# A change to a kernel

A Trainium2 kernel in raw Bass. Each change is traced through the code before it is run; then its result is given, and at the end why.

## The inputs

The reference program's inputs, by name, type and shape:

~~~text
x: float32 [128, 128, 384]
adj: bool [128, 128, 128]
L0_gnn_Wq: float32 [384, 384]
L0_gnn_bq: float32 [384]
L0_gnn_Wk: float32 [384, 384]
L0_gnn_bk: float32 [384]
L0_gnn_Wv: float32 [384, 384]
L0_gnn_bv: float32 [384]
L0_gnn_Wf: float32 [384, 384]
L0_gnn_bf: float32 [384]
L1_gnn_Wq: float32 [384, 384]
L1_gnn_bq: float32 [384]
L1_gnn_Wk: float32 [384, 384]
L1_gnn_bk: float32 [384]
L1_gnn_Wv: float32 [384, 384]
L1_gnn_bv: float32 [384]
L1_gnn_Wf: float32 [384, 384]
L1_gnn_bf: float32 [384]
~~~

## The kernel

This version passes the check below. Parts that the changes do not touch are left out, as marked.

~~~python
from contextlib import ExitStack
import numpy as np
import concourse.bass as bass
from concourse import mybir
F32 = mybir.dt.float32
F16 = mybir.dt.float16
U8 = mybir.dt.uint8
I32 = mybir.dt.int32
ALU = mybir.AluOpType
ACT = mybir.ActivationFunctionType
AX_X = mybir.AxisListType.X
P = 128
EPS = 1e-5
NEG = 9000000000000000.0
LAYERS = 2
def build(nc, x, adj, layers, out):
    GRAPHS, NODES, H = x.shape
    HEADS = 6
    DH = H // HEADS
    KT = H // P
    PER = 4
    TOK = PER * NODES
    GROUPS = GRAPHS // PER
    PAIRS = HEADS // 2
    assert NODES == P and GROUPS % 2 == 0
    HS = 4.0
    PROJ_TOP = 2.0 ** 12
    OUT_TOP = 2.0 ** 8
    LEAST = 2.0 ** -20
    FIRST, LAST = -1, LAYERS * GROUPS
    AHEAD = 4
    LOOP_AT = 6
    X_BUFFERS = 7
    BODY = 2 * X_BUFFERS
    ROUNDS = (LAST - AHEAD - 3 - LOOP_AT) // BODY
    CONSTS = 3
    CHUNKS = 2 * KT
    SQ = 32
    QUADS = P // SQ
    RUN = KT * SQ
    P_RUN = HEADS * SQ
    PIECES = (((0, 1), (2, 3, 4)), ((5, 6), (7, 8)), ((9, 10), (11, 12, 13)), ((14, 15), (16, 17)))
    QK_BANKS = 2
    def exists(t):
        return 0 <= t <= LAST - 1
    def unit_no(t):
        return min(t, LAST)
    def layer_of(t):
        return 0 if t < AHEAD else 1 if t >= LAST - AHEAD else (t - AHEAD + 1) % 2
    def group_of(t):
        if t < AHEAD:
            return t
        if t >= LAST - AHEAD:
            return t - LAST + GROUPS
        return (t - AHEAD) // 2 if layer_of(t) else (t + AHEAD - 1) // 2
    def first_layer_slot(group):
        return group if group < AHEAD else 2 * group - AHEAD + 1
    def chunks_done(i, part):
        return [p // KT for p in PIECES[i][part] if p % KT == KT - 1]
    def unit_count(t, m, each=1, plus=0):
        return each * unit_no(t) + plus + (m * (each * BODY) if m is not None else 0)
    def group_count(t, m, each=1, plus=0):
        return each * group_of(t) + plus + (m * (each * BODY // 2) if m is not None else 0)
    def adj_count(t, m):
        return 16 * (unit_no(t) // 2 + 1) + (m * (16 * BODY // 2) if m is not None else 0)
    def x_count(group, m):
        return 16 * (group // X_BUFFERS + 1) + (m * 16 if m is not None else 0)
    def wait(eng, sem, value):
        if isinstance(value, int) and value <= 0:
            return
        eng.wait_ge(sem, value)
    def wait_apart(eng, count, sem, value):
        if isinstance(value, int):
            wait(eng, sem, value)
            return
        eng.reg_mov(count, value)
        eng.wait_ge(consts_set, CONSTS)
        eng.wait_ge(sem, count)
    def graph_at(t, i, steps):
        return t + (i + steps) // PER, (i + steps) % PER
    def pair_at(t, i):
        return [graph_at(t, i, -4), graph_at(t, i, -3)] if i % 2 else []
    def over_slots(eng, slot):
        for t in range(FIRST, LOOP_AT):
            slot(t, None)
        with eng.Fori(0, ROUNDS) as m:
            for t in range(LOOP_AT, LOOP_AT + BODY):
                slot(t, m)
        for t in range(LOOP_AT + BODY * ROUNDS, LAST + 2):
            slot(t, None)
    with ExitStack() as ctx:
        def sb(name, shape, dt):
            return ctx.enter_context(nc.sbuf_tensor(name, shape, dt))
        def bank(name):
            return ctx.enter_context(nc.psum_tensor(name, [P, 512], F32))
        def sem(name):
            return ctx.enter_context(nc.semaphore(name))
        NAMES = ("q", "k", "v", "f")
        w_raw = [[sb(f"w{n}_raw{l}", [P, KT, H], F32) for n in NAMES] for l in range(LAYERS)]
        w_hi = [[sb(f"w{n}_hi{l}", [P, KT, H], F16) for n in NAMES] for l in range(LAYERS)]
# ... lines 101 to 104 left out
        out_bias = [sb(f"out_bias{l}", [P, H], F32) for l in range(LAYERS)]
        ones = sb("ones", [P, P], F32)
        ident = sb("ident", [P, P], F32)
        minus_half = sb("minus_half", [P, 1], F32)
        largest = sb("largest", [P, 6], F32)
        largest_all = sb("largest_all", [P, 6], F32)
        peak = sb("peak", [6, 1], F32)
        peaks = sb("peaks", [6, 6], F32)
# ... lines 113 to 117 left out
        both = sb("both", [P, 2], F32)
        exp_scale = [sb(f"exp_scale{l}", [P, 1], F32) for l in range(LAYERS)]
        out_scale = [sb(f"out_scale{l}", [P, 1], F32) for l in range(LAYERS)]
# ... lines 121 to 138 left out
        h_dram = nc.dram_tensor("h_dram", (PER, QUADS, SQ, QUADS, RUN), F32, kind="Internal").ap()
        p_dram = nc.dram_tensor("p_dram", (PER, QUADS, SQ, QUADS, P_RUN), F32, kind="Internal").ap()
        ht_hi = [sb(f"ht_hi{b}", [P, KT, TOK], F16) for b in range(2)]
        ht_lo = [sb(f"ht_lo{b}", [P, KT, TOK], F16) for b in range(2)]
# ... lines 143 to 145 left out
        probs = [sb(f"probs{k}", [P, HEADS, NODES], F32) for k in range(2)]
# ... lines 147 to 149 left out
        row_rcp = [sb(f"row_rcp{k}", [P, HEADS], F32) for k in range(2)]
        ct_hi = [sb(f"ct_hi{k}", [P, KT, NODES], F16) for k in range(2)]
        ct_lo = [sb(f"ct_lo{k}", [P, KT, NODES], F16) for k in range(2)]
        ps_scores = [bank("ps_scores0"), bank("ps_scores1")]
        ps_ctx = [bank("ps_ctx0"), bank("ps_ctx1")]
        ps_out = bank("ps_out")
        ps_v = bank("ps_v")
        ps_qk = [bank(f"ps_qk{k}") for k in range(QK_BANKS)]
        CAST_ORDER = (2, 0, 1, 3)
        x_loaded = [[sem(f"x_loaded{b}_{i}") for i in range(PER)] for b in range(X_BUFFERS)]
        adj_loaded = [sem("adj_loaded0"), sem("adj_loaded1")]
        w_loaded = [[sem(f"w{n}_loaded{l}") for n in NAMES] for l in range(LAYERS)]
        b_loaded = [sem("b_loaded0"), sem("b_loaded1")]
        f_loaded = sem("f_loaded")
# ... lines 164 to 166 left out
        largest_found = sem("largest_found")
        largest_turned = sem("largest_turned")
        peaks_set = sem("peaks_set")
        largest_shared = sem("largest_shared")
        scales_set = sem("scales_set")
        w_hi_set = sem("w_hi_set")
        weights_set = sem("weights_set")
        v_bias_spread = sem("v_bias_spread")
        out_bias_summed = sem("out_bias_summed")
        out_bias_set = sem("out_bias_set")
        mask_set = sem("mask_set")
        stats_found = sem("stats_found")
# ... lines 179 to 190 left out
        v_set = sem("v_set")
# ... lines 192 to 195 left out
        masked = sem("masked")
# ... lines 197 to 204 left out
        ct_hi_set = sem("ct_hi_set")
        ct_set = sem("ct_set")
        out_summed = sem("out_summed")
        out_added = sem("out_added")
        stored = [sem(f"stored{i}") for i in range(PER)]
        def x_of(t):
            return x_tile[group_of(t) % X_BUFFERS]
        def out_bank(t, i):
            return ps_out if t < LAST - 2 else (ps_v, ps_qk[0])[i % 2]
        def moved_in_order(tile):
            return tile[:, :, :].rearrange("p a (c k) -> p c a k", c=KT)
        def in_order(view):
            return view.rearrange("p c (a k) -> p c a k", a=QUADS)
        def head_of(s):
            return 2 * (s % PAIRS) + s // PAIRS
        block = ctx.enter_context(nc.Block())
        @block.sync
        def _(sp):
# ... lines 223 to 245 left out
            def load_weight(l, j):
                sp.dma_start(w_raw[l][j][:, :, :], layers[l]["W" + NAMES[j]].rearrange("(c p) n -> p c n", p=P)
                             ).then_inc(w_loaded[l][j], 16)
            def load_out_bias(l):
                wait(sp, out_bias_summed, l)
                sp.dma_start(f_bias_raw[:, :], layers[l]["bf"].rearrange("(a n) -> a n", a=1)).then_inc(f_loaded, 16)
            def keep_blocks(t, i, blocked, blocks, dram, kept, back, m):
                wait_apart(sp, count, back[i], unit_count(t, m, 16 * QUADS))
                wait_apart(sp, count, blocked, unit_count(t, m, PER, i + 1))
                sp.dma_start(dram[i, :, :, :, :].rearrange("a r b n -> (a r) b n"), blocks[i % 2][:, :, :]
                             ).then_inc(kept[i], 16)
# ... lines 257 to 262 left out
            def store(t, i, m):
                graph = group_count(t, m, PER, i)
                if m is not None:
                    graph = sp.snap(graph)
                sp.wait_ge(out_added, unit_count(t, m, PER, i + 1))
                sp.dma_start(out[bass.ds(graph, 1), :, :].rearrange("b n d -> n (b d)"),
                             x_of(t)[:, i, :]).then_inc(stored[i], 16)
            def slot(t, m):
                for i in range(PER):
                    pu, pi = graph_at(t, i, -2)
                    hu, hi = graph_at(t, i, 9)
                    su, si = graph_at(t, i, -5)
                    if exists(pu):
                        keep_blocks(pu, pi, p_blocked, p_blocks, p_dram, p_kept, p_back, m)
                    if exists(hu):
                        keep_blocks(hu, hi, h_blocked, h_blocks, h_dram, h_kept, h_back, m)
                    if exists(su) and layer_of(su) == 1:
                        store(su, si, m)
                    if i == 0 and exists(t + 2):
                        load_adj(t + 2, m)
                    if (t, i) == (-1, 0):
                        load_weight(1, 0)
                    if (t, i) == (-1, 1):
                        load_weight(1, 1)
                    if exists(t + 4) and layer_of(t + 4) == 0:
                        load_x(t + 4, i, m)
                    if exists(pu):
                        bring_back(pu, pi, p_dram, p_moved, p_kept, p_back, ctx_summed, m)
                    if exists(hu):
                        bring_back(hu, hi, h_dram, h_moved, h_kept, h_back, ht_set, m)
# ... lines 293 to 321 left out
        def _(pool):
# ... lines 323 to 334 left out
            def add_out_bias(t, i, m):
                l = layer_of(t)
                xs = x_of(t)[:, i, :]
                pool.wait_ge(h_ready, unit_count(t, m, PER, i + 1))
                if unit_no(t) <= AHEAD and i == 0:
                    pool.wait_ge(out_bias_set, l + 1)
                nc.gpsimd.tensor_tensor(xs, xs, out_bias[l][:, :], ALU.add).then_inc(res_ready, 1)
            def negate_max(t, i, m):
                wait_apart(pool, count, exp_done, unit_count(t, m, PER, i - 1))
                wait_apart(pool, count, masked, unit_count(t, m, PER, i + 1))
                nc.gpsimd.tensor_scalar(exp_bias[i % 2][:, :], row_max[i % 2][:, :], exp_scale[layer_of(t)][:, :],
                                        -1.0, ALU.mult, ALU.mult).then_inc(bias_ready, 1)
            def scale_probs(t, i, m):
                pool.wait_ge(rcp_ready, unit_count(t, m, PER, i + 1))
                nc.gpsimd.tensor_tensor(probs[i % 2][:, :, :], probs[i % 2][:, :, :],
                                        row_rcp[i % 2][:, :].rearrange("p (a o) -> p a o", o=1)
                                        .to_broadcast([P, HEADS, NODES]), ALU.mult).then_inc(probs_ready, 1)
            def h_lo(t, i, m):
                b, rows = unit_no(t) % 2, slice(i * NODES, (i + 1) * NODES)
                pool.wait_ge(ht_hi_set, unit_count(t, m, PER, i + 1))
                nc.gpsimd.tensor_tensor(in_order(ht_lo[b][:, :, rows]), moved_in_order(h_moved[i % 2]),
                                        in_order(ht_hi[b][:, :, rows]), ALU.subtract).then_inc(ht_set, 1)
            def slot(t, m):
                for i in range(PER):
                    nu, ni = graph_at(t, i, 10)
                    hu, hi = graph_at(t, i, 8)
                    pu, pi = graph_at(t, i, -1)
                    if exists(nu):
                        norm(nu, ni, m)
                    if exists(t + 1):
                        add_out_bias(t + 1, i, m)
                    if exists(pu):
                        scale_probs(pu, pi, m)
                    if exists(t):
                        negate_max(t, i, m)
                    if exists(hu):
                        h_lo(hu, hi, m)
            nc.gpsimd.memset(minus_half[:, :], -0.5).then_inc(consts_set, 1)
            nc.gpsimd.memset(ones[:, :], 1.0).then_inc(consts_set, 1)
            nc.gpsimd.memset(ident[:, :], 0.0).then_inc(consts_set, 1)
            pool.wait_ge(consts_set, CONSTS)
            nc.gpsimd.affine_select(out=ident[:, :], in_=ident[:, :], compare_op=ALU.not_equal, fill=1.0,
# ... lines 377 to 385 left out
        def _(pe):
            def turn_largest(l):
                pe.wait_ge(largest_found, 5 * (l + 1))
                wait(pe, scales_set, l)
                pe.transpose(ps_out[0:6, 0:P], largest[:, :], ident[:, :]).then_inc(largest_turned, 1)
            def share_largest(l):
                pe.wait_ge(peaks_set, l + 1)
                pe.matmul(ps_out[:, 0:6], ones[0:6, :], peaks[:, :], start=True, stop=True).then_inc(largest_shared, 1)
            def sum_out_bias(l):
                pe.wait_ge(v_bias_spread, l + 1)
                pe.wait_ge(w_loaded[l][3], 16)
                pe.wait_ge(f_loaded, 16 * (l + 1))
                wait(pe, out_bias_set, l)
                acc = ps_ctx[0][:, 0:H]
                for c in range(KT):
                    pe.matmul(acc, v_bias_wide[:, c, :], w_raw[l][3][:, c, :], start=(c == 0), stop=False)
                pe.matmul(acc, ones[0:1, :], f_bias_raw[0:1, :], start=False, stop=True).then_inc(out_bias_summed, 1)
            def three(acc, a_hi, a_lo, b_hi, b_lo, first=True, last=True):
                pe.matmul(acc, a_hi, b_hi, start=first, stop=False)
                pe.matmul(acc, a_hi, b_lo, start=False, stop=False)
                return pe.matmul(acc, a_lo, b_hi, start=False, stop=last)
            def project_v(t, i, m):
                b, l = unit_no(t) % 2, layer_of(t)
                pe.wait_ge(ht_set, unit_count(t, m, PER, i + 1))
                if unit_no(t) <= AHEAD and i == 0:
                    pe.wait_ge(weights_set, 4 * l + CAST_ORDER.index(2) + 1)
                wait(pe, v_set, unit_count(t, m, PER, i))
                rows = slice(i * NODES, (i + 1) * NODES)
                for c in range(KT):
                    mm = three(ps_v[:, 0:H], ht_hi[b][:, c, rows], ht_lo[b][:, c, rows], w_hi[l][2][:, c, :],
                               w_lo[l][2][:, c, :], c == 0, c == KT - 1)
                mm.then_inc(v_projected, 1)
            def project_qk(t, piece, m):
                b, l = unit_no(t) % 2, layer_of(t)
                chunk, c = piece // KT, piece % KT
                if piece == 0:
                    pe.wait_ge(ht_set, unit_count(t, m, PER, PER))
                if c == 0 and chunk % KT == 0 and unit_no(t) <= AHEAD:
                    pe.wait_ge(weights_set, 4 * l + CAST_ORDER.index(chunk // KT) + 1)
                if c == 0:
                    wait(pe, qk_set, unit_count(t, m, CHUNKS, chunk - QK_BANKS + 1))
                which, cols = chunk // KT, slice((chunk % KT) * P, (chunk % KT + 1) * P)
                mm = three(ps_qk[chunk % QK_BANKS][:, :], w_hi[l][which][:, c, cols],
                           w_lo[l][which][:, c, cols], ht_hi[b][:, c, :], ht_lo[b][:, c, :], c == 0, c == KT - 1)
                if c == KT - 1:
                    mm.then_inc(qk_projected, 1)
            def apply_probs(t, i, m):
                b = unit_no(t) % 2
                if (t, i) == (0, 0):
                    pe.wait_ge(out_bias_set, LAYERS)
                wait(pe, ct_set, unit_count(t, m, PER, i - 1))
                pe.wait_ge(v_set, unit_count(t, m, PER, i + 1))
                pe.wait_ge(p_back[i], unit_count(t, m, 16 * QUADS, 16 * QUADS))
                turned = p_moved[i % 2][:, :, :].rearrange("p a (s k) -> p s a k", s=HEADS)
                for c in range(PAIRS):
                    for odd in range(2):
                        hd = 2 * c + odd
                        mm = pe.matmul(ps_ctx[i % 2][odd * DH:(odd + 1) * DH, c * P:(c + 1) * P],
                                       v[b][:, i, hd * DH:(hd + 1) * DH], turned[:, odd * PAIRS + c, :, :],
                                       start=True, stop=True)
                mm.then_inc(ctx_summed, 1)
            def score(t, i, m):
                b = unit_no(t) % 2
                if i == 0:
                    pe.wait_ge(qk_set, unit_count(t, m, CHUNKS, CHUNKS))
                wait(pe, masked, unit_count(t, m, PER, i))
                cols = slice(i * NODES, (i + 1) * NODES)
                for c in range(PAIRS):
                    for q, k, first, last in ((qk_hi, qk_hi, True, False), (qk_hi, qk_lo, False, False),
                                              (qk_lo, qk_hi, False, True)):
                        for odd in range(2):
                            rows = slice(odd * DH, (odd + 1) * DH)
                            mm = pe.matmul(ps_scores[odd][:, c * P:(c + 1) * P], q[b][rows, c, cols],
                                           k[b][rows, KT + c, cols], start=first, stop=last)
                mm.then_inc(scored, 1)
            def output(t, i, m):
                l = layer_of(t)
                if t < LAST - 2:
                    wait(pe, out_added, unit_count(t, m, PER, i))
                else:
                    wait(pe, out_added, unit_count(t, m, PER, i - 1))
                if (t, i) == (0, 0):
                    pe.wait_ge(scales_set, LAYERS)
                pe.wait_ge(ct_set, unit_count(t, m, PER, i + 1))
                if unit_no(t) <= AHEAD and i == 0:
                    pe.wait_ge(weights_set, 4 * l + CAST_ORDER.index(3) + 1)
                for c in range(KT):
                    mm = three(out_bank(t, i)[:, 0:H], ct_hi[i % 2][:, c, :], ct_lo[i % 2][:, c, :], w_hi[l][3][:, c, :],
                               w_lo[l][3][:, c, :], c == 0, c == KT - 1)
                mm.then_inc(out_summed, 1)
            def slot(t, m):
                for i in range(PER):
                    ou, oi = graph_at(t, i, -4)
                    if exists(t + 1):
                        project_v(t + 1, i, m)
                    if exists(t):
                        score(t, i, m)
                    for pu, pi in pair_at(t, i):
                        if exists(pu):
                            apply_probs(pu, pi, m)
                    if (t, i) == (0, 0):
                        sum_out_bias(1)
                    if exists(t + 1):
                        for piece in PIECES[i][0] + PIECES[i][1]:
                            project_qk(t + 1, piece, m)
                    if exists(ou):
                        output(ou, oi, m)
                    if (t, i) == (-1, 3):
                        turn_largest(1)
                    if (t, i) == (0, 0):
                        share_largest(1)
            pe.wait_ge(ident_set, 1)
            turn_largest(0)
            share_largest(0)
            sum_out_bias(0)
            over_slots(pe, slot)
        @block.scalar
        def _(act):
            def weights_hi(l, j):
                act.wait_ge(scales_set, l + 1)
                nc.scalar.activation(w_hi[l][j][:, :, :], w_raw[l][j][:, :, :], ACT.Copy,
                                     scale=w_scale[l][:, j:j + 1]).then_inc(w_hi_set, 1)
            def relu(t, i, m):
                wait(act, h_blocked, unit_count(t, m, PER, i - 1))
                act.wait_ge(norm_ready, unit_count(t, m, PER, i + 1))
                xs = x_of(t)[:, i, :]
                nc.scalar.activation(h[i % 2][:, :], xs, ACT.Relu, bias=shift[i % 2][:, :],
                                     scale=rstd[i % 2][:, :]).then_inc(h_ready, 1)
            def h_hi(t, i, m):
                b, rows = unit_no(t) % 2, slice(i * NODES, (i + 1) * NODES)
                if i == 0:
                    wait(act, qk_projected, unit_count(t - 2, m, CHUNKS, CHUNKS))
                act.wait_ge(h_back[i], unit_count(t, m, 16 * QUADS, 16 * QUADS))
                nc.scalar.activation(in_order(ht_hi[b][:, :, rows]), moved_in_order(h_moved[i % 2]), ACT.Copy
                                     ).then_inc(ht_hi_set, 1)
            def v_out(t, i, m):
                b = unit_no(t) % 2
                vu, vi = graph_at(t, i, -2 * PER)
                wait(act, ctx_summed, unit_count(vu, m, PER, vi + 1))
                act.wait_ge(v_projected, unit_count(t, m, PER, i + 1))
                nc.scalar.activation(v[b][:, i, :], ps_v[:, 0:H], ACT.Copy).then_inc(v_set, 1)
            def qk_hi_out(t, chunk, m):
                b = unit_no(t) % 2
                act.wait_ge(qk_projected, unit_count(t, m, CHUNKS, chunk + 1))
                nc.scalar.activation(qk_hi[b][:, chunk, :], ps_qk[chunk % QK_BANKS][:, :], ACT.Identity,
                                     bias=qk_bias[layer_of(t)][:, chunk // KT, chunk % KT:chunk % KT + 1]
                                     ).then_inc(qk_hi_set, 1)
            def ctx_hi(t, i, m):
                wait(act, out_summed, unit_count(t, m, PER, i - 1))
                act.wait_ge(ctx_summed, unit_count(t, m, PER, i + 1))
                nc.scalar.activation(ct_hi[i % 2][:, :, :], ps_ctx[i % 2][:, 0:H].rearrange("p (c k) -> p c k", c=KT),
                                     ACT.Copy).then_inc(ct_hi_set, 1)
            def exp(t, i, m):
                wait(act, rcp_ready, unit_count(t, m, PER, i - 1))
                act.wait_ge(bias_ready, unit_count(t, m, PER, i + 1))
                for s in range(HEADS):
                    ins = nc.scalar.activation(probs[i % 2][:, s, :], probs[i % 2][:, s, :], ACT.Exp,
                                               bias=exp_bias[i % 2][:, s:s + 1], scale=exp_scale[layer_of(t)][:, :],
                                               accum_out=row_sum[i % 2][:, s:s + 1])
                ins.then_inc(exp_done, 1)
            def make_mask(t, m):
                b, l = unit_no(t) % 2, layer_of(t)
                act.wait_ge(adj_loaded[b], adj_count(t, m))
                nc.scalar.activation(mask[b][:, :, :], adj_u8[b][:, :, :], ACT.Identity,
                                     bias=mask_shift[l][:, :], scale=mask_scale[l][:, :]).then_inc(mask_set, 1)
            def slot(t, m):
                for i in range(PER):
                    nu, ni = graph_at(t, i, 10)
                    pu, pi = graph_at(t, i, -1)
                    hu, hi = graph_at(t, i, 8)
                    if exists(pu):
                        exp(pu, pi, m)
                    if exists(t + 1):
                        v_out(t + 1, i, m)
                    if t == 1:
                        weights_hi(1, CAST_ORDER[i])
                    for cu, ci in pair_at(t, i):
                        if exists(cu):
                            ctx_hi(cu, ci, m)
                    if exists(t + 1):
                        for chunk in chunks_done(i, 0):
                            qk_hi_out(t + 1, chunk, m)
                    if exists(nu):
                        relu(nu, ni, m)
                    if exists(hu):
                        h_hi(hu, hi, m)
                    if exists(t + 1):
                        if i == 2:
                            make_mask(t + 1, m)
                        for chunk in chunks_done(i, 1):
                            qk_hi_out(t + 1, chunk, m)
            for i in range(PER):
                relu(0, i, None)
            for i in range(2):
                h_hi(0, i, None)
# ... lines 581 to 590 left out
        def _(dve):
            count = dve.alloc_register("count")
            chained = [0]
            def then(instruction):
                chained[0] += 1
                instruction.then_inc(setup_chain, 1)
                dve.wait_ge(setup_chain, chained[0])
            def spread_v_bias(l):
                dve.wait_ge(b_loaded[l], 48)
                wait(dve, out_bias_summed, l)
                for c in range(KT):
                    ins = nc.vector.tensor_scalar(v_bias_wide[:, c, :], ones[:, :], v_bias_raw[l][:, c:c + 1], None,
                                                  ALU.mult)
                ins.then_inc(v_bias_spread, 1)
            def find_largest_bias(l):
                dve.wait_ge(b_loaded[l], 48)
                nc.vector.tensor_reduce(largest[:, 4:6], qk_bias_raw[l][:, :, :], AX_X, ALU.max,
                                        apply_absolute_value=True).then_inc(largest_found, 1)
            def find_largest(l, j):
                dve.wait_ge(w_loaded[l][j], 16)
                nc.vector.tensor_reduce(largest[:, j:j + 1], w_raw[l][j][:, :, :].rearrange("p c n -> p (c n)"),
                                        AX_X, ALU.max, apply_absolute_value=True).then_inc(largest_found, 1)
            def find_peaks(l):
                dve.wait_ge(largest_turned, l + 1)
                then(nc.vector.tensor_reduce(peak[:, :], ps_out[0:6, 0:P], AX_X, ALU.max))
                nc.vector.tensor_scalar(peaks[:, :], ident[0:6, 0:6], peak[:, :], None, ALU.mult).then_inc(peaks_set, 1)
            def find_scales(l):
                dve.wait_ge(largest_shared, l + 1)
                then(nc.vector.tensor_copy(largest_all[:, :], ps_out[:, 0:6]))
                then(nc.vector.tensor_scalar(bound[:, 0:3], largest_all[:, 0:3], float(H), LEAST, ALU.mult, ALU.max))
                nc.vector.tensor_scalar(bound[:, 3:4], largest_all[:, 3:4], LEAST, None, ALU.max)
                then(nc.vector.tensor_tensor(bound[:, 0:2], bound[:, 0:2], largest_all[:, 4:6], ALU.add))
                then(nc.vector.tensor_scalar(power[:, :].bitcast(I32), bound[:, :].bitcast(I32), 0x7F800000, None,
                                             ALU.bitwise_and))
                nc.vector.tensor_tensor(both[:, :], power[:, 0:4:2], power[:, 1:4:2], ALU.mult)
                then(nc.vector.reciprocal(inverse[:, :], power[:, :]))
                nc.vector.tensor_scalar(w_scale[l][:, 0:3], inverse[:, 0:3], PROJ_TOP, None, ALU.mult)
                nc.vector.tensor_scalar(w_scale[l][:, 3:4], inverse[:, 3:4], OUT_TOP, None, ALU.mult)
                nc.vector.tensor_scalar(b_scale[:, :], inverse[:, 0:2], PROJ_TOP * HS, None, ALU.mult)
                nc.vector.tensor_scalar(out_scale[l][:, :], both[:, 1:2], 1.0 / (PROJ_TOP * HS * OUT_TOP), None,
                                        ALU.mult)
                then(nc.vector.tensor_scalar(exp_scale[l][:, :], both[:, 0:1],
                                             float(DH) ** -0.5 / (PROJ_TOP * HS) ** 2, None, ALU.mult))
                then(nc.vector.reciprocal(exp_inverse[:, :], exp_scale[l][:, :]))
                nc.vector.tensor_scalar(mask_scale[l][:, :], exp_inverse[:, :], NEG, None, ALU.mult)
                nc.vector.tensor_scalar(mask_shift[l][:, :], exp_inverse[:, :], -NEG, None, ALU.mult)
                for j in range(2):
                    ins = nc.vector.tensor_scalar(qk_bias[l][:, j, :], qk_bias_raw[l][:, j, :], b_scale[:, j:j + 1],
                                                  None, ALU.mult)
                ins.then_inc(scales_set, 1)
            def weights_lo(l, j):
                dve.wait_ge(w_hi_set, 4 * l + CAST_ORDER.index(j) + 1)
                nc.vector.scalar_tensor_tensor(out=w_lo[l][j][:, :, :], in0=w_raw[l][j][:, :, :],
                                               scalar=w_scale[l][:, j:j + 1], in1=w_hi[l][j][:, :, :],
                                               op0=ALU.mult, op1=ALU.subtract).then_inc(weights_set, 1)
            def keep_out_bias(l):
                dve.wait_ge(out_bias_summed, l + 1)
                nc.vector.tensor_copy(out_bias[l][:, :], ps_ctx[0][:, 0:H]).then_inc(out_bias_set, 1)
            def statistics(t, i, m):
                done = unit_count(t, m, PER, i + 1)
                g = group_of(t)
                wait(dve, norm_ready, unit_count(t, m, PER, i - 1))
                if layer_of(t) == 0:
                    dve.wait_ge(x_loaded[g % X_BUFFERS][i], x_count(g, m))
                if layer_of(t) == 1:
                    dve.wait_ge(out_added, unit_count(first_layer_slot(g), m, PER, i + 1))
                xs = x_of(t)[:, i, :]
                nc.vector.bn_stats(stats[i % 2][:, :], xs).then_inc(stats_found, 1)
                wait_apart(dve, count, stats_found, done)
                nc.vector.bn_aggr(mean_var[i % 2][:, :], stats[i % 2][:, :]).then_inc(mean_found, 1)
            def turn_blocks(out, view, cols):
                return nc.vector.transpose(out.rearrange("p b (c k) -> p b c k", c=cols),
                                           view.rearrange("p (c b r) -> p b c r", c=cols, b=QUADS))
            def h_turn(t, i, m):
                du, di = graph_at(t, i, -2)
                if exists(du):
                    wait_apart(dve, count, h_kept[di], unit_count(du, m, 16, 16))
                wait_apart(dve, count, h_ready, unit_count(t, m, PER, i + 1))
                turn_blocks(h_blocks[i % 2][:, :, :], h[i % 2][:, :], KT).then_inc(h_blocked, 1)
            def probs_turn(t, i, m):
                du, di = graph_at(t, i, -2)
                if exists(du):
                    wait_apart(dve, count, p_kept[di], unit_count(du, m, 16, 16))
                wait_apart(dve, count, probs_ready, unit_count(t, m, PER, i + 1))
                turn_blocks(p_blocks[i % 2][:, :, :], probs[i % 2][:, :, :].rearrange("p a k -> p (a k)"), HEADS
                            ).then_inc(p_blocked, 1)
            def invert_sums(t, i, m):
                wait_apart(dve, count, exp_done, unit_count(t, m, PER, i + 1))
                wait(dve, probs_ready, unit_count(t, m, PER, i - 1))
                nc.vector.reciprocal(row_rcp[i % 2][:, :], row_sum[i % 2][:, :]).then_inc(rcp_ready, 1)
            def ctx_lo(t, i, m):
                dve.wait_ge(ct_hi_set, unit_count(t, m, PER, i + 1))
                nc.vector.tensor_tensor(ct_lo[i % 2][:, :, :], ps_ctx[i % 2][:, 0:H].rearrange("p (c k) -> p c k", c=KT),
                                        ct_hi[i % 2][:, :, :], ALU.subtract).then_inc(ct_set, 1)
            def qk_lo_out(t, chunk, m):
                b = unit_no(t) % 2
                dve.wait_ge(qk_hi_set, unit_count(t, m, CHUNKS, chunk + 1))
                nc.vector.scalar_tensor_tensor(
                    out=qk_lo[b][:, chunk, :], in0=ps_qk[chunk % QK_BANKS][:, :],
                    scalar=qk_bias[layer_of(t)][:, chunk // KT, chunk % KT:chunk % KT + 1],
                    in1=qk_hi[b][:, chunk, :], op0=ALU.add, op1=ALU.subtract).then_inc(qk_set, 1)
            def mask_and_max(t, i, m):
                b = unit_no(t) % 2
                if i == 0:
                    wait_apart(dve, count, mask_set, unit_count(t, m, 1, 1))
                wait_apart(dve, count, p_blocked, unit_count(t, m, PER, i - 1))
                wait_apart(dve, count, scored, unit_count(t, m, PER, i + 1))
                for s in range(HEADS):
                    ins = nc.vector.tensor_tensor_reduce(
                        probs[i % 2][:, s, :], ps_scores[s // PAIRS][:, (s % PAIRS) * P:(s % PAIRS + 1) * P],
                        mask[b][:, i, :], 1.0, -3.0e38, ALU.add, ALU.max, row_max[i % 2][:, s:s + 1])
                ins.then_inc(masked, 1)
            def add_residual(t, i, m):
                l = layer_of(t)
                dve.wait_ge(res_ready, unit_count(t, m, PER, i + 1))
                dve.wait_ge(out_summed, unit_count(t, m, PER, i + 1))
                xs = x_of(t)[:, i, :]
                nc.vector.scalar_tensor_tensor(out=xs, in0=out_bank(t, i)[:, 0:H], scalar=out_scale[l][:, :], in1=xs,
                                               op0=ALU.mult, op1=ALU.add).then_inc(out_added, 1)
            def slot(t, m):
                for i in range(PER):
                    hu, hi = graph_at(t, i, 9)
                    ou, oi = graph_at(t, i, -5)
                    pu, pi = graph_at(t, i, -2)
                    eu, ei = graph_at(t, i, -1)
                    su, si = graph_at(t, i, 11)
                    if exists(pu):
                        probs_turn(pu, pi, m)
                    if exists(hu):
                        h_turn(hu, hi, m)
                    if exists(ou):
                        add_residual(ou, oi, m)
                    if exists(su):
                        statistics(su, si, m)
                    if exists(eu):
                        invert_sums(eu, ei, m)
                    if exists(t):
                        mask_and_max(t, i, m)
                    for cu, ci in pair_at(t, i):
                        if exists(cu):
                            ctx_lo(cu, ci, m)
                    if (t, i) == (-1, 0):
                        find_largest_bias(1)
                    if (t, i) == (-1, 1):
                        find_largest(1, 3)
                        find_largest(1, 2)
                        spread_v_bias(1)
                    if (t, i) == (-1, 2):
                        find_largest(1, 0)
                    if (t, i) == (-1, 3):
                        find_largest(1, 1)
                    if (t, i) == (0, 0):
                        find_peaks(1)
                        keep_out_bias(1)
                    if (t, i) == (0, 1):
                        find_scales(1)
                    if t == 1:
                        weights_lo(1, CAST_ORDER[i])
                    if exists(t + 1):
                        for chunk in chunks_done(i, 0) + chunks_done(i, 1):
                            qk_lo_out(t + 1, chunk, m)
            dve.wait_ge(consts_set, CONSTS)
            for i in range(PER):
                statistics(0, i, None)
                if i >= 2:
# ... lines 756 to 758 left out
                find_largest(0, j)
            spread_v_bias(0)
            find_peaks(0)
            find_scales(0)
            h_turn(0, 2, None)
            h_turn(0, 3, None)
            for j in CAST_ORDER:
                weights_lo(0, j)
            keep_out_bias(0)
            for i in range(3):
                statistics(1, i, None)
            h_turn(1, 0, None)
            over_slots(dve, slot)
_WEIGHTS = ("Wq", "bq", "Wk", "bk", "Wv", "bv", "Wf", "bf")
def kernel(**inputs):
# ... lines 774 to 777 left out
    for name, a in inputs.items():
        a = np.ascontiguousarray(a)
        arrays[f"in_{name}"] = a
        aps[name] = nc.dram_tensor(f"in_{name}", a.shape, mybir.dt.from_np(a.dtype), kind="ExternalInput").ap()
    out = nc.dram_tensor("out_x", inputs["x"].shape, F32, kind="ExternalOutput").ap()
# ... lines 783 to 787 left out
~~~

## The check

Each version is built for the chip and then run in the instruction-level simulator with its race detector on. The run must end, and the outputs must be finite and agree with the reference within bounds. A version can fail by a data race, a semaphore race, a deadlock, NaN or inf, wrong values, a read of memory that it has not written, or a refusal by the build. The simulator fills memory that was never written with NaN and refuses most reads of bytes that still belong to an earlier tile.

## Change 1, to the kernel above

~~~diff
--- before.py
+++ after.py
@@ -39,7 +39,7 @@
     QUADS = P // SQ
     RUN = KT * SQ
     P_RUN = HEADS * SQ
-    PIECES = (((0, 1), (2, 3, 4)), ((5, 6), (7, 8)), ((9, 10), (11, 12, 13)), ((14, 15), (16, 17)))
+    PIECES = (((0, 1), (2, 3)), ((4, 5), (6, 7, 8)), ((9, 10), (11, 12)), ((13, 14), (15, 16, 17)))
     QK_BANKS = 2
     def exists(t):
         return 0 <= t <= LAST - 1
@@ -79,7 +79,7 @@
     def graph_at(t, i, steps):
         return t + (i + steps) // PER, (i + steps) % PER
     def pair_at(t, i):
-        return [graph_at(t, i, -4), graph_at(t, i, -3)] if i % 2 else []
+        return [] if i % 2 else [graph_at(t, i, -4), graph_at(t, i, -3)]
     def over_slots(eng, slot):
         for t in range(FIRST, LOOP_AT):
             slot(t, None)
@@ -150,10 +150,8 @@
         row_rcp = [sb(f"row_rcp{k}", [P, HEADS], F32) for k in range(2)]
         ct_hi = [sb(f"ct_hi{k}", [P, KT, NODES], F16) for k in range(2)]
         ct_lo = [sb(f"ct_lo{k}", [P, KT, NODES], F16) for k in range(2)]
-        ps_scores = [bank("ps_scores0"), bank("ps_scores1")]
-        ps_ctx = [bank("ps_ctx0"), bank("ps_ctx1")]
-        ps_out = bank("ps_out")
-        ps_v = bank("ps_v")
+        ps_scores = [bank(f"ps_scores{k}") for k in range(4)]
+        ps_shared = [bank("ps_shared0"), bank("ps_shared1")]
         ps_qk = [bank(f"ps_qk{k}") for k in range(QK_BANKS)]
         CAST_ORDER = (2, 0, 1, 3)
         x_loaded = [[sem(f"x_loaded{b}_{i}") for i in range(PER)] for b in range(X_BUFFERS)]
@@ -168,6 +166,7 @@
         largest_turned = sem("largest_turned")
         peaks_set = sem("peaks_set")
         largest_shared = sem("largest_shared")
+        largest_taken = sem("largest_taken")
         scales_set = sem("scales_set")
         w_hi_set = sem("w_hi_set")
         weights_set = sem("weights_set")
@@ -209,8 +208,15 @@
         stored = [sem(f"stored{i}") for i in range(PER)]
         def x_of(t):
             return x_tile[group_of(t) % X_BUFFERS]
-        def out_bank(t, i):
-            return ps_out if t < LAST - 2 else (ps_v, ps_qk[0])[i % 2]
+        def score_bank(i, odd):
+            return ps_scores[2 * (i % 2) + odd]
+        def ctx_bank(i):
+            return ps_shared[i % 2]
+        def out_bank(i):
+            return ps_shared[i % 2]
+        def v_bank(i):
+            return ps_shared[1 - i % 2]
+        ps_largest, ps_bias = ps_scores[2], ps_scores[3]
         def moved_in_order(tile):
             return tile[:, :, :].rearrange("p a (c k) -> p c a k", c=KT)
         def in_order(view):
@@ -386,17 +392,17 @@
         def _(pe):
             def turn_largest(l):
                 pe.wait_ge(largest_found, 5 * (l + 1))
-                wait(pe, scales_set, l)
-                pe.transpose(ps_out[0:6, 0:P], largest[:, :], ident[:, :]).then_inc(largest_turned, 1)
+                wait(pe, largest_taken, l)
+                pe.transpose(ps_largest[0:6, 0:P], largest[:, :], ident[:, :]).then_inc(largest_turned, 1)
             def share_largest(l):
                 pe.wait_ge(peaks_set, l + 1)
-                pe.matmul(ps_out[:, 0:6], ones[0:6, :], peaks[:, :], start=True, stop=True).then_inc(largest_shared, 1)
+                pe.matmul(ps_largest[:, 0:6], ones[0:6, :], peaks[:, :], start=True, stop=True).then_inc(largest_shared, 1)
             def sum_out_bias(l):
                 pe.wait_ge(v_bias_spread, l + 1)
                 pe.wait_ge(w_loaded[l][3], 16)
                 pe.wait_ge(f_loaded, 16 * (l + 1))
                 wait(pe, out_bias_set, l)
-                acc = ps_ctx[0][:, 0:H]
+                acc = ps_bias[:, 0:H]
                 for c in range(KT):
                     pe.matmul(acc, v_bias_wide[:, c, :], w_raw[l][3][:, c, :], start=(c == 0), stop=False)
                 pe.matmul(acc, ones[0:1, :], f_bias_raw[0:1, :], start=False, stop=True).then_inc(out_bias_summed, 1)
@@ -409,10 +415,17 @@
                 pe.wait_ge(ht_set, unit_count(t, m, PER, i + 1))
                 if unit_no(t) <= AHEAD and i == 0:
                     pe.wait_ge(weights_set, 4 * l + CAST_ORDER.index(2) + 1)
-                wait(pe, v_set, unit_count(t, m, PER, i))
+                cu, ci = graph_at(t, i, -7)
+                ou, oi = graph_at(t, i, -9)
+                if i % 2 == 0 and exists(cu):
+                    pe.wait_ge(ct_set, unit_count(cu, m, PER, ci + 1))
+                elif i % 2 and exists(ou):
+                    pe.wait_ge(out_added, unit_count(ou, m, PER, oi + 1))
+                else:
+                    wait(pe, v_set, unit_count(t, m, PER, i - 1))
                 rows = slice(i * NODES, (i + 1) * NODES)
                 for c in range(KT):
-                    mm = three(ps_v[:, 0:H], ht_hi[b][:, c, rows], ht_lo[b][:, c, rows], w_hi[l][2][:, c, :],
+                    mm = three(v_bank(i)[:, 0:H], ht_hi[b][:, c, rows], ht_lo[b][:, c, rows], w_hi[l][2][:, c, :],
                                w_lo[l][2][:, c, :], c == 0, c == KT - 1)
                 mm.then_inc(v_projected, 1)
             def project_qk(t, piece, m):
@@ -431,16 +444,18 @@
                     mm.then_inc(qk_projected, 1)
             def apply_probs(t, i, m):
                 b = unit_no(t) % 2
-                if (t, i) == (0, 0):
-                    pe.wait_ge(out_bias_set, LAYERS)
-                wait(pe, ct_set, unit_count(t, m, PER, i - 1))
-                pe.wait_ge(v_set, unit_count(t, m, PER, i + 1))
+                vu, vi = graph_at(t, i, 5 if i % 2 else 7)
+                if (i % 2 == 0 or t == 0) and exists(vu):
+                    pe.wait_ge(v_set, unit_count(vu, m, PER, vi + 1))
+                else:
+                    pe.wait_ge(out_added, unit_count(t, m, PER, i - 1))
+                    pe.wait_ge(v_set, unit_count(t, m, PER, i + 1))
                 pe.wait_ge(p_back[i], unit_count(t, m, 16 * QUADS, 16 * QUADS))
                 turned = p_moved[i % 2][:, :, :].rearrange("p a (s k) -> p s a k", s=HEADS)
                 for c in range(PAIRS):
                     for odd in range(2):
                         hd = 2 * c + odd
-                        mm = pe.matmul(ps_ctx[i % 2][odd * DH:(odd + 1) * DH, c * P:(c + 1) * P],
+                        mm = pe.matmul(ctx_bank(i)[odd * DH:(odd + 1) * DH, c * P:(c + 1) * P],
                                        v[b][:, i, hd * DH:(hd + 1) * DH], turned[:, odd * PAIRS + c, :, :],
                                        start=True, stop=True)
                 mm.then_inc(ctx_summed, 1)
@@ -448,51 +463,52 @@
                 b = unit_no(t) % 2
                 if i == 0:
                     pe.wait_ge(qk_set, unit_count(t, m, CHUNKS, CHUNKS))
-                wait(pe, masked, unit_count(t, m, PER, i))
+                if (t, i) == (0, 0):
+                    pe.wait_ge(largest_taken, LAYERS)
+                    pe.wait_ge(out_bias_set, LAYERS)
+                wait(pe, masked, unit_count(t, m, PER, i - 1))
                 cols = slice(i * NODES, (i + 1) * NODES)
                 for c in range(PAIRS):
                     for q, k, first, last in ((qk_hi, qk_hi, True, False), (qk_hi, qk_lo, False, False),
                                               (qk_lo, qk_hi, False, True)):
                         for odd in range(2):
                             rows = slice(odd * DH, (odd + 1) * DH)
-                            mm = pe.matmul(ps_scores[odd][:, c * P:(c + 1) * P], q[b][rows, c, cols],
+                            mm = pe.matmul(score_bank(i, odd)[:, c * P:(c + 1) * P], q[b][rows, c, cols],
                                            k[b][rows, KT + c, cols], start=first, stop=last)
                 mm.then_inc(scored, 1)
             def output(t, i, m):
                 l = layer_of(t)
-                if t < LAST - 2:
-                    wait(pe, out_added, unit_count(t, m, PER, i))
-                else:
-                    wait(pe, out_added, unit_count(t, m, PER, i - 1))
-                if (t, i) == (0, 0):
-                    pe.wait_ge(scales_set, LAYERS)
+                vu, vi = graph_at(t, i, 7)
+                if i % 2 and exists(vu):
+                    pe.wait_ge(v_set, unit_count(vu, m, PER, vi + 1))
                 pe.wait_ge(ct_set, unit_count(t, m, PER, i + 1))
                 if unit_no(t) <= AHEAD and i == 0:
                     pe.wait_ge(weights_set, 4 * l + CAST_ORDER.index(3) + 1)
                 for c in range(KT):
-                    mm = three(out_bank(t, i)[:, 0:H], ct_hi[i % 2][:, c, :], ct_lo[i % 2][:, c, :], w_hi[l][3][:, c, :],
+                    mm = three(out_bank(i)[:, 0:H], ct_hi[i % 2][:, c, :], ct_lo[i % 2][:, c, :], w_hi[l][3][:, c, :],
                                w_lo[l][3][:, c, :], c == 0, c == KT - 1)
                 mm.then_inc(out_summed, 1)
             def slot(t, m):
                 for i in range(PER):
                     ou, oi = graph_at(t, i, -4)
-                    if exists(t + 1):
-                        project_v(t + 1, i, m)
-                    if exists(t):
+                    if exists(t) and i % 2 == 0:
                         score(t, i, m)
+                        score(t, i + 1, m)
                     for pu, pi in pair_at(t, i):
                         if exists(pu):
                             apply_probs(pu, pi, m)
-                    if (t, i) == (0, 0):
-                        sum_out_bias(1)
+                    if t == FIRST:
+                        project_v(t + 1, i, m)
                     if exists(t + 1):
                         for piece in PIECES[i][0] + PIECES[i][1]:
                             project_qk(t + 1, piece, m)
+                    if exists(t + 1) and t != FIRST:
+                        project_v(t + 1, i, m)
                     if exists(ou):
                         output(ou, oi, m)
                     if (t, i) == (-1, 3):
                         turn_largest(1)
-                    if (t, i) == (0, 0):
+                        sum_out_bias(1)
                         share_largest(1)
             pe.wait_ge(ident_set, 1)
             turn_largest(0)
@@ -523,7 +539,7 @@
                 vu, vi = graph_at(t, i, -2 * PER)
                 wait(act, ctx_summed, unit_count(vu, m, PER, vi + 1))
                 act.wait_ge(v_projected, unit_count(t, m, PER, i + 1))
-                nc.scalar.activation(v[b][:, i, :], ps_v[:, 0:H], ACT.Copy).then_inc(v_set, 1)
+                nc.scalar.activation(v[b][:, i, :], v_bank(i)[:, 0:H], ACT.Copy).then_inc(v_set, 1)
             def qk_hi_out(t, chunk, m):
                 b = unit_no(t) % 2
                 act.wait_ge(qk_projected, unit_count(t, m, CHUNKS, chunk + 1))
@@ -533,7 +549,7 @@
             def ctx_hi(t, i, m):
                 wait(act, out_summed, unit_count(t, m, PER, i - 1))
                 act.wait_ge(ctx_summed, unit_count(t, m, PER, i + 1))
-                nc.scalar.activation(ct_hi[i % 2][:, :, :], ps_ctx[i % 2][:, 0:H].rearrange("p (c k) -> p c k", c=KT),
+                nc.scalar.activation(ct_hi[i % 2][:, :, :], ctx_bank(i)[:, 0:H].rearrange("p (c k) -> p c k", c=KT),
                                      ACT.Copy).then_inc(ct_hi_set, 1)
             def exp(t, i, m):
                 wait(act, rcp_ready, unit_count(t, m, PER, i - 1))
@@ -555,8 +571,6 @@
                     hu, hi = graph_at(t, i, 8)
                     if exists(pu):
                         exp(pu, pi, m)
-                    if exists(t + 1):
-                        v_out(t + 1, i, m)
                     if t == 1:
                         weights_hi(1, CAST_ORDER[i])
                     for cu, ci in pair_at(t, i):
@@ -574,6 +588,7 @@
                             make_mask(t + 1, m)
                         for chunk in chunks_done(i, 1):
                             qk_hi_out(t + 1, chunk, m)
+                        v_out(t + 1, i, m)
             for i in range(PER):
                 relu(0, i, None)
             for i in range(2):
@@ -612,11 +627,13 @@
                                         AX_X, ALU.max, apply_absolute_value=True).then_inc(largest_found, 1)
             def find_peaks(l):
                 dve.wait_ge(largest_turned, l + 1)
-                then(nc.vector.tensor_reduce(peak[:, :], ps_out[0:6, 0:P], AX_X, ALU.max))
+                then(nc.vector.tensor_reduce(peak[:, :], ps_largest[0:6, 0:P], AX_X, ALU.max))
                 nc.vector.tensor_scalar(peaks[:, :], ident[0:6, 0:6], peak[:, :], None, ALU.mult).then_inc(peaks_set, 1)
+            def take_largest(l):
+                dve.wait_ge(largest_shared, l + 1)
+                nc.vector.tensor_copy(largest_all[:, :], ps_largest[:, 0:6]).then_inc(largest_taken, 1)
             def find_scales(l):
-                dve.wait_ge(largest_shared, l + 1)
-                then(nc.vector.tensor_copy(largest_all[:, :], ps_out[:, 0:6]))
+                dve.wait_ge(largest_taken, l + 1)
                 then(nc.vector.tensor_scalar(bound[:, 0:3], largest_all[:, 0:3], float(H), LEAST, ALU.mult, ALU.max))
                 nc.vector.tensor_scalar(bound[:, 3:4], largest_all[:, 3:4], LEAST, None, ALU.max)
                 then(nc.vector.tensor_tensor(bound[:, 0:2], bound[:, 0:2], largest_all[:, 4:6], ALU.add))
@@ -645,7 +662,7 @@
                                                op0=ALU.mult, op1=ALU.subtract).then_inc(weights_set, 1)
             def keep_out_bias(l):
                 dve.wait_ge(out_bias_summed, l + 1)
-                nc.vector.tensor_copy(out_bias[l][:, :], ps_ctx[0][:, 0:H]).then_inc(out_bias_set, 1)
+                nc.vector.tensor_copy(out_bias[l][:, :], ps_bias[:, 0:H]).then_inc(out_bias_set, 1)
             def statistics(t, i, m):
                 done = unit_count(t, m, PER, i + 1)
                 g = group_of(t)
@@ -680,7 +697,7 @@
                 nc.vector.reciprocal(row_rcp[i % 2][:, :], row_sum[i % 2][:, :]).then_inc(rcp_ready, 1)
             def ctx_lo(t, i, m):
                 dve.wait_ge(ct_hi_set, unit_count(t, m, PER, i + 1))
-                nc.vector.tensor_tensor(ct_lo[i % 2][:, :, :], ps_ctx[i % 2][:, 0:H].rearrange("p (c k) -> p c k", c=KT),
+                nc.vector.tensor_tensor(ct_lo[i % 2][:, :, :], ctx_bank(i)[:, 0:H].rearrange("p (c k) -> p c k", c=KT),
                                         ct_hi[i % 2][:, :, :], ALU.subtract).then_inc(ct_set, 1)
             def qk_lo_out(t, chunk, m):
                 b = unit_no(t) % 2
@@ -697,7 +714,7 @@
                 wait_apart(dve, count, scored, unit_count(t, m, PER, i + 1))
                 for s in range(HEADS):
                     ins = nc.vector.tensor_tensor_reduce(
-                        probs[i % 2][:, s, :], ps_scores[s // PAIRS][:, (s % PAIRS) * P:(s % PAIRS + 1) * P],
+                        probs[i % 2][:, s, :], score_bank(i, s // PAIRS)[:, (s % PAIRS) * P:(s % PAIRS + 1) * P],
                         mask[b][:, i, :], 1.0, -3.0e38, ALU.add, ALU.max, row_max[i % 2][:, s:s + 1])
                 ins.then_inc(masked, 1)
             def add_residual(t, i, m):
@@ -705,7 +722,7 @@
                 dve.wait_ge(res_ready, unit_count(t, m, PER, i + 1))
                 dve.wait_ge(out_summed, unit_count(t, m, PER, i + 1))
                 xs = x_of(t)[:, i, :]
-                nc.vector.scalar_tensor_tensor(out=xs, in0=out_bank(t, i)[:, 0:H], scalar=out_scale[l][:, :], in1=xs,
+                nc.vector.scalar_tensor_tensor(out=xs, in0=out_bank(i)[:, 0:H], scalar=out_scale[l][:, :], in1=xs,
                                                op0=ALU.mult, op1=ALU.add).then_inc(out_added, 1)
             def slot(t, m):
                 for i in range(PER):
@@ -716,10 +733,10 @@
                     su, si = graph_at(t, i, 11)
                     if exists(pu):
                         probs_turn(pu, pi, m)
+                    if exists(ou):
+                        add_residual(ou, oi, m)
                     if exists(hu):
                         h_turn(hu, hi, m)
-                    if exists(ou):
-                        add_residual(ou, oi, m)
                     if exists(su):
                         statistics(su, si, m)
                     if exists(eu):
@@ -739,9 +756,6 @@
                         find_largest(1, 0)
                     if (t, i) == (-1, 3):
                         find_largest(1, 1)
-                    if (t, i) == (0, 0):
-                        find_peaks(1)
-                        keep_out_bias(1)
                     if (t, i) == (0, 1):
                         find_scales(1)
                     if t == 1:
@@ -749,6 +763,10 @@
                     if exists(t + 1):
                         for chunk in chunks_done(i, 0) + chunks_done(i, 1):
                             qk_lo_out(t + 1, chunk, m)
+                    if (t, i) == (-1, 3):
+                        find_peaks(1)
+                        keep_out_bias(1)
+                        take_largest(1)
             dve.wait_ge(consts_set, CONSTS)
             for i in range(PER):
                 statistics(0, i, None)
@@ -759,6 +777,7 @@
                 find_largest(0, j)
             spread_v_bias(0)
             find_peaks(0)
+            take_largest(0)
             find_scales(0)
             h_turn(0, 2, None)
             h_turn(0, 3, None)
~~~

### Trace

1. Inventory, in diff order.
- `PIECES` regroups the qk pieces over the four steps; `pair_at` moves the ctx pairs to even `i`.
- PSUM becomes four `ps_scores`, two `ps_shared`, two `ps_qk`. `largest_taken` is new, as are `score_bank`, `ctx_bank`, `v_bank`; `out_bank` is redefined; `ps_largest`/`ps_bias` alias `ps_scores[2]`/`[3]`.
- PE setup: `turn_largest`, `share_largest`, `sum_out_bias` get new banks, and `turn_largest` a new wait.
- `project_v`, `apply_probs`, `score`, `output` get new banks and waits. The PE slot scores in pairs, moves `project_v` behind `project_qk`, and moves layer 1 setup to (-1,3).
- ACT: `v_out` reads `v_bank(i)` and moves to the end of the step; `ctx_hi` reads `ctx_bank`.
- DVE: `take_largest` is split out, banks are renamed, `add_residual` goes before `h_turn`, and layer 1 setup goes to the end of (-1,3).

2. Space and pieces. The banks total 4 + 2 + 2 = 8, each [P,512] F32 = 2 KiB, which the Trainium skill's PSUM page gives as the whole of PSUM. With KT = 3, chunks end at pieces 2, 5, 8, 11, 14, 17, which lie in parts (0,1), (1,0), (1,1), (2,1), (3,0), (3,1). Each chunk is issued by PE in the same step in which ACT and DVE take it. The wait for chunk c needs chunk c-2, always taken earlier. Closed.

3. Setup. `turn_largest(1)` waits `largest_taken` ≥ 1, so `ps_largest` from layer 0 is read. `share_largest(1)` waits `peaks_set` ≥ 2, after `find_peaks(1)`. `sum_out_bias(1)` waits `out_bias_set` ≥ 1. DVE at (-1,3) runs find_peaks, keep_out_bias, take_largest; PE runs turn, sum, share, so every producer precedes its taker. `score(0,0)` waits `largest_taken` ≥ 2 and `out_bias_set` ≥ 2 before the score banks are written, and score (0,1) follows it on PE. Any deadlock through `f_loaded` rests on where `load_out_bias` is called, which is left out.

4. Scores. With G = 4t+i, `score(G)` waits `masked` ≥ G-1, so mask_and_max(G-2), the previous user of that bank pair, is done. DVE reads pair `i%2` only. Closed by `wait(pe, masked, unit_count(t, m, PER, i - 1))`.

5. Does moving `project_v` behind `project_qk` expose `ht_hi`? `h_hi(t,0)` waits only `qk_projected` of t-2, and project_v(t-2,3) now comes later. But ACT's own `v_out(t-2,3)` at the end of slot (t-3,3) waited `v_projected`, ahead of `h_hi(t,0)` in ACT order. `h_lo` follows `ht_hi_set`. Closed.

6. Shared banks in steady state. At even step g: apply(g-4) on bank 0, apply(g-3) on bank 1, project_v(g+4) on bank 1, output(g-4) on bank 0. At g+1: project_v(g+5) on bank 0, output(g-3) on bank 1.
- project_v even waits `ct_set` for (g+4)-7 = g-3, the ctx held by bank 1. Good.
- project_v odd waits `out_added` for (g+5)-9 = g-4. Good.
- output odd G waits `v_set` for G+7, which is in bank 1. Good.
- output even G writes over ctx G, after `ct_set` ≥ G+1. Good.
- apply even G waits `v_set` for G+7, projected in the previous step on bank 0. Good.
- apply odd G: the last user of bank 1 is output(G-2), issued one step before. The else branch waits `out_added` ≥ G-1, so add_residual(G-2) is done. Good.

7. First trips. project_v(0..7): even G up to 6 and odd G up to 7 fall to `v_set` ≥ G-1, the previous v on that bank; no ctx or output came between. G = 8 waits ct_set ≥ 2, G = 9 waits out_added ≥ 1. Closed.
 apply(0), step 4: vu = 7, `v_set` ≥ 8. apply(1), step 4: t = 0, vu = 6, `v_set` ≥ 7; no output has used bank 1 yet. Closed.

8. apply(2) and apply(3), step 6. For (0,3): `if (i % 2 == 0 or t == 0) and exists(vu)` is taken, with vu from graph_at(0,3,5) = graph 8. The only bank wait is `v_set` ≥ 9. But project_v(8) was issued at step 4 and output(1) at step 5, also on `ps_shared[1]`. Its reader is add_residual(1), DVE step 6 (`graph_at(t, i, -5)`). Here `out_added` ≥ 2 is required by nothing in this branch. Is it ordered some other way?

9. PE waits between output(1) and apply(3):
- score(6): `masked` ≥ 5; score(7): `masked` ≥ 6, i.e. mask_and_max(5), DVE step 5.
- apply(2): vu = 9, `v_set` ≥ 10. v_out(9) is ACT step 5; project_v(9) waited `out_added` ≥ 1, meaning graph 0 only. ACT step 5 before it (exp(4), weights_hi, qk_hi_out, relu(15), h_hi(13)) waits on nothing of DVE step 6.
- `p_back[2]`, then `p_back[3]`: keep_blocks(3) on SP step 5 waits `p_blocked` ≥ 4, which is probs_turn(3), DVE step 5. The h part of that SP step waits h_turn(14), also DVE step 5. Store has no layer 1 unit so early. bring_back's body is left out; its arguments are `p_kept`, `p_back` and `ctx_summed`, none a counter of add_residual.
 DVE runs probs_turn(4) and then add_residual(1) only in step 6. No signal from it reaches PE before apply(3).

10. So apply(3)'s start matmuls into `ctx_bank(3)` = `ps_shared[1]` and add_residual(1)'s read of `out_bank(1)` = `ps_shared[1]` are unordered. The PSUM page says a TensorE write with a VectorE read on the same bank and quadrant must be kept apart by a semaphore. The DMA round trip for graph 3 makes the read likely to be earlier in time, but that is no order.

11. Remaining places. At the end, even G without G+7 falls to `out_added` ≥ G-1, which is right. Deadlock: DVE step g add_residual(g-5) needs output(g-5) of PE step g-1; apply(g-3) needs it in step g; project_v even needs ctx_lo in DVE step g, after mask_and_max(g), whose score opens PE step g. v_out(g+4) comes after ctx_hi in ACT. No cycle. `then` around the largest copy is replaced by the `largest_taken` wait, closed.

12. Weighing. One fault is found: the `t == 0` arm covers i = 3 as well as i = 1 and drops the `out_added` wait for graph 1. It is unordered in the straight-line prologue, so it is met on every run by a detector that goes by order. Values would probably still be right by timing. The forecast is a data race on `ps_shared[1]` between apply_probs(0,3) and add_residual(0,1).

Verdict before the run: it fails with a data race (chance of passing: 12 in 100).

### Result

The version failed with a data race.

~~~text
PsumBankConflict: PSUM bank conflict (core 0): PE WRITE(ps_shared1) and the earlier DVE READ(ps_shared1) both use PSUM bank 5, partitions 0-31, and nothing orders them: the earlier instruction is DVE instruction #212 and engine PE is only synchronized with DVE instructions through #207.
Prior Instruction I-21258 : DVE TensorScalarPtr wait:S[out_summed]>=2 out=[dt.float32@x_tile0_set+384:[[1536, 128], [1, 384]]] in=[dt.float32@ps_shared1_set:[[512, 128], [1, 384]], dt.float32@out_scale0_set:[[1, 128], [1, 1]], dt.float32@x_tile0_set+384:[[1536, 128], [1, 384]]] op0=AluOpType.mult reverse0=False op1=AluOpType.add reverse1=False apply_transpose=False is_tensor_scalar_addr=False is_scalar_tensor_tensor=True is_tensor_tensor_scan=False negate_second_output=False  update:S[out_added]++1
Current Instruction I-8091 :  PE Matmult wait:S[p_back3]>=64 out=[dt.float32@ps_shared1_set:[[512, 64], [1, 128]]] in=[dt.float32@p_moved1_set:[[768, 128], [192, 4], [1, 32]], dt.float32@v0_set+1152:[[1536, 128], [1, 64]]] start_tensor_calc=True stop_tensor_calc=True tile_size=(128, 64) tile_position=(0, 0) 
~~~

## Trying a fix

Steps 8 to 10 found this. DVE #212, the `out_summed` ≥ 2 read of `ps_shared1`, is add_residual(0,1); the PE Matmult behind `p_back3` ≥ 64 is apply_probs(0,3), ordered only after #207. The `t == 0` arm must admit i = 1 alone, so i = 3 waits `out_added`.

~~~diff
--- before.py
+++ after.py
@@ -446,5 +446,5 @@
                 b = unit_no(t) % 2
                 vu, vi = graph_at(t, i, 5 if i % 2 else 7)
-                if (i % 2 == 0 or t == 0) and exists(vu):
+                if (i % 2 == 0 or (t, i) == (0, 1)) and exists(vu):
                     pe.wait_ge(v_set, unit_count(vu, m, PER, vi + 1))
                 else:
~~~

Graph 3 now waits `out_added` ≥ 2, as every later odd graph waits for graph G-2. Graph 8's v is already read, since output(1) waited `v_set` ≥ 9. DVE reaches add_residual(1) at step 6 with output(1) issued at PE step 5, so no cycle appears. Graph 1 keeps its arm, since no output precedes it. The risk left is a later fault that the early stop hid, in the loop, tail or left-out lines. Chance of passing: 86 in 100.

The patched version passed the check.

The pass confirms that `out_added` ≥ 2 closes this fault and that no later fault was hidden behind it in the simulator; the patched version was not run on a chip. The patch cures the fault and adds no more order than is needed. It gives up only apply_probs(0,3) starting before add_residual(0,1) has read the bank. The printed code shows no second place to mend.

## Why change 1 failed

The rule is in the Trainium skill's PSUM page: guard PSUM by bank and quadrant across engines. Before the change the two results never met in one bank: the context had `ps_ctx`, guarded by `ct_set`, and the output had `ps_out` (in the last units `ps_v` and `ps_qk[0]`), guarded by `out_added`.

On a chip nothing holds PE back either. If the accesses overlap, that page gives `PSUM_COLLISION` and wrong reads; if the write comes first, the sum is lost. Graph 3's DMA round trip makes overlap unlikely (not run).

The trace in hindsight. The forecast before the first run was right. Steps 8, 9 and 10 decided it and hold. Step 9's path through bring_back rested on a left-out body; the message, with PE synchronized only through #207, settles that no order arrives that way. Step 3's doubt over where `load_out_bias` is called also rested on left-out lines; the patched version's pass settles it for the simulator.

To carry over. When PSUM banks are merged so that several kinds of result rotate through one, work out for each branch that picks a wait, prologue special cases included, which instruction last read the bank, at every index the condition admits, and check that the wait taken, or another chain of waits, orders that reader before the new write.
